# A change to a kernel

A Trainium2 kernel in raw Bass. Each change is traced through the code before it is run; then its result is given, and at the end why.

## The inputs

From the reference program:

~~~python
kernel_name = 'mk_xattn_ffn_d4_seqx_r8_612d60'
~~~

The reference program's inputs, by name, type and shape:

~~~text
x: float32 [8, 128, 128]
ctx_1024: float32 [8, 128, 128]
L0_xattn_wq_w: float32 [128, 128]
L0_xattn_wq_b: float32 [128]
L0_xattn_wk_w: float32 [128, 128]
L0_xattn_wk_b: float32 [128]
L0_xattn_wv_w: float32 [128, 128]
L0_xattn_wv_b: float32 [128]
L0_xattn_wo_w: float32 [128, 128]
L0_xattn_wo_b: float32 [128]
L0_ffn_Wg: float32 [128, 8]
L0_ffn_gamma: float32 [8, 128]
L0_ffn_beta: float32 [8, 128]
L0_ffn_W1: float32 [8, 128, 512]
L0_ffn_b1: float32 [8, 512]
L0_ffn_W2: float32 [8, 512, 128]
L0_ffn_b2: float32 [8, 128]
L1_xattn_Wk: float32 [128, 128]
L1_xattn_bk: float32 [128]
L1_xattn_Wv: float32 [128, 128]
L1_xattn_bv: float32 [128]
L1_xattn_Wq: float32 [16, 128, 128]
L1_xattn_bq: float32 [16, 128]
L1_xattn_Wo: float32 [2048, 128]
L1_xattn_bo: float32 [128]
L1_xattn_Wg: float32 [128, 512]
L1_xattn_bg: float32 [512]
L1_xattn_Wl: float32 [128, 512]
L1_xattn_bl: float32 [512]
L1_xattn_Wm: float32 [512, 128]
L1_xattn_bm: float32 [128]
L1_xattn_g1: float32 [128]
L1_xattn_b1: float32 [128]
L1_xattn_g2: float32 [128]
L1_xattn_b2: float32 [128]
L1_ffn_Wg: float32 [128, 16]
L1_ffn_bg: float32 [16]
L1_ffn_bias: float32 [16]
L1_ffn_W1: float32 [16, 128, 256]
L1_ffn_b1: float32 [16, 256]
L1_ffn_W2: float32 [16, 256, 128]
L1_ffn_b2: float32 [16, 128]
L2_xattn_Wq: float32 [128, 128]
L2_xattn_bq: float32 [128]
L2_xattn_Wk: float32 [128, 128]
L2_xattn_bk: float32 [128]
L2_xattn_Wv: float32 [128, 128]
L2_xattn_bv: float32 [128]
L2_xattn_Wo: float32 [128, 128]
L2_xattn_bo: float32 [128]
L2_ffn_router_w: float32 [8, 128]
L2_ffn_w_gate: float32 [8, 128, 512]
L2_ffn_w_up: float32 [8, 128, 512]
L2_ffn_w_down: float32 [8, 512, 128]
L3_xattn_w_sim: float32 [384]
L3_xattn_b_sim: float32 [1]
L3_xattn_W_qv: float32 [512, 128]
L3_xattn_b_qv: float32 [128]
L3_ffn_router_w: float32 [8, 128]
L3_ffn_router_b: float32 [8]
L3_ffn_w1: float32 [8, 128, 512]
L3_ffn_b1: float32 [8, 512]
L3_ffn_w2: float32 [8, 512, 128]
L3_ffn_b2: float32 [8, 128]
L3_ffn_gamma: float32 [128]
L3_ffn_beta: float32 [128]
~~~

## The kernel

This version passes the check below. Parts that the changes do not touch are left out, as marked.

~~~python
import concourse.bass as bass
from concourse import mybir
from contextlib import ExitStack
NB, P, D = 8, 128, 128
T = NB * P
H = 16
DH = D // H
E0, F0 = 8, 512
E1, F1 = 16, 256
E2, F2 = 8, 512
F3 = 512
FM = 512
# ... lines 13 to 22 left out
_place(COLS, [("bq0", 1), ("bk0", 1), ("gamma0", E0), ("beta0", E0 + 1), ("b1_0", E0 * F0 // P),
              ("bk1", 1), ("bq1", H), ("bg1", FM // P), ("bl1", FM // P), ("b1_1", E1 * F1 // P),
              ("bq2", 1), ("bk2", 1), ("w1s", 1), ("w2s", 1), ("w3s", 1), ("b1_3", F3 // P)])
_place(ROWS, [("bv0", D), ("bo0", D), ("bv1", D), ("bo1", D), ("bm1", D), ("g1", D), ("be1", D),
              ("g2", D), ("be2", D), ("bv2", D), ("bo2", D), ("b2_3", D), ("g3", D), ("be3", D),
              ("bqv", D), ("rbg", E1), ("rbias", E1), ("bsim", 1)])
_place(SQS, [("wq0", D), ("wk0", D), ("wv0", D), ("wo0", D), ("r0", E0), ("wk1", D), ("wv1", D),
             ("r1", E1), ("wq2", D), ("wk2", D), ("wv2", D), ("wo2", D), ("r2", E2), ("wqv", 4 * D)])
# ... lines 31 to 37 left out
def pipelined(eng, order, groups, iterations, close):
    for stage, n, back in stages(order, groups, True, False):
        stage(0, n)
    close()
    with eng.Fori(1, iterations) as it:
        for stage, n, back in stages(order, groups, True, True):
            stage(it - back, n)
        close()
    for stage, n, back in stages(order, groups, False, True):
        stage(iterations - 1, n)
    close()
class Steps:
    def __init__(self, eng, sem):
        self.eng, self.sem, self.n = eng, sem, 0
    def one(self):
        self.n += 1
        return 1
    def close(self):
# ... lines 56 to 59 left out
def build(nc, x_in, ctx_in, ctxT_in, cols_in, rows_in, sq_in, w0_in, w1q_in, w1o_in, w1m_in, w1_in,
# ... lines 61 to 68 left out
    with ctx:
        def sb(name, shape, dt=F32):
            return ctx.enter_context(nc.sbuf_tensor(name, shape, dt))
        def sem(name):
            return ctx.enter_context(nc.semaphore(name))
        x = sb("x_tok", [P, NB, D])
        xn = sb("xn_tok", [P, NB, D])
        xnT = sb("xn_feat", [D, T])
        ctxT = sb("ctx_feat", [D, T])
        kT = sb("keys_feat", [D, T])
        qT = sb("queries_feat", [D, T])
        iv = sb("values_ctx", [P, NB, D])
        mv = sb("values_state", [P, NB, D])
        xm = iv
        ctx_tok = mv
        att = sb("att_tok", [P, NB, D])
        attT = sb("att_feat", [D, T])
        prob = sb("probabilities", [P, 2, H, P])
        probT = sb("probabilities_keys", [P, 2, H, P])
        scratch = sb("scratch", [P, 10, 512])
        def part(at, **sizes):
# ... lines 90 to 96 left out
        v_wide = part(2, t=32)
        v_kept = part(4, t=32)
        qh = part(0, t=P)
        qmk = part(2, t=P)
        mva = part(4, t=D)
        heads = part(6, t=D)
        headsT = part(8, t=P)
        hT = sb("hidden", [P, 2, 4, 512])
        normed = sb("expert_input", [D, 2, T])
# ... lines 106 to 118 left out
        ident = sb("identity", [P, P])
# ... lines 120 to 150 left out
        batt = probT[0:NB, 1, 8, :]
        batt2 = probT[0:NB, 1, 9, :]
        bstat = sb("row_weights_stats", [NB, 4])
        batt_col = sb("row_weights", [P, NB])
        hc_bar = sb("hc_bar", [D, NB])
        def col(name, i=0, n=1):
            at = COLS[name][0] + i
            return cols[:, bass.ds(at, n)] if not isinstance(at, int) else cols[:, at:at + n]
# ... lines 159 to 161 left out
        def row_b(name):
            return row(name)[:, None, :].broadcast_to([P, NB, D])
        def w(name, i=0, n=None):
            at, size = SQS[name]
            return sq[:, at + i:at + i + (n or size)]
        bank = [ctx.enter_context(nc.psum_tensor(f"bank{i}", [P, 512], F32)) for i in range(8)]
        def b4(i):
            return bank[i][:, :].rearrange("p (a b) -> p a b", a=4)
# ... lines 170 to 183 left out
        dve_steps = sem("dve_steps")
# ... lines 185 to 194 left out
        qkv_ready_pool = sem("qkv_ready_pool")
        qk_ready = sem("qk_ready")
        qk_free = sem("qk_free")
        scores_done = sem("scores_done")
        neg_max_ready = sem("neg_max_ready")
        probs_ready = sem("probs_ready")
        probsT_done = sem("probsT_done")
# ... lines 202 to 209 stand in the diff
        keptT_done = sem("keptT_done")
        v_kept_ready = sem("v_kept_ready")
        att_ready = sem("att_ready")
        exps_done = sem("exps_done")
        scores_free = sem("scores_free")
        inverse_ready = sem("inverse_ready")
        turn_free = sem("turn_free")
# ... lines 217 to 249 left out
        w_in_free = [sem("w_in_free0"), sem("w_in_free1")]
        w_out_free = [sem("w_out_free0"), sem("w_out_free1")]
        y_done = sem("y_done")
        y_free = sem("y_free")
        result_ready = sem("result_ready")
        store_done = sem("store_done")
        x3_sim = sem("x3_sim")
# ... lines 257 to 267 stand in the diff
        x3_bexp = sem("x3_bexp")
        x3_b = sem("x3_b")
        x3_bT = sem("x3_bT")
        x3_bTe = sem("x3_bTe")
        x3_hc = sem("x3_hc")
        x3_feats = sem("x3_feats")
        x3_out = sem("x3_out")
# ... lines 275 to 279 left out
        class FFN:
# ... lines 281 to 283 left out
            def w1(self, part, sub, fc):
                return part[:, sub, fc * P:(fc + 1) * P]
            def up(self, part, sub, fc):
                at = self.FC * P + fc * P
                return part[:, sub, at:at + P]
# ... lines 289 to 303 left out
        def halves(eng, order, f, close, between={}, before_last=None):
# ... lines 305 to 310 left out
            close()
            if iterations > 1:
                with eng.Fori(1, iterations) as i:
                    for stage, n, back in stages(order, groups, True, True):
                        stage(i - back, n)
                    close()
# ... lines 317 to 320 left out
            close()
        @block.sync
        def _(sp):
# ... lines 324 to 328 left out
            sp.dma_start(rows[:, :], rows_in.broadcast_to([P, ROWS["end"]])).then_inc(rows_loaded, 16)
# ... lines 330 to 353 left out
            sp.dma_start(ctx_tok[:, :, :], ctx_in).then_inc(ctx_tok_loaded, 16)
            load_experts(w2_in, ffn2)
            load_weights(w3_in, ffn3, 0)
            for half in range(2):
                sp.wait_ge(result_ready, 1)
                sp.sem_inc(result_ready, -1)
                four = slice(4 * half, 4 * half + 4)
                sp.dma_start(out[:, four, :], x[:, four, :]).then_inc(store_done, 16)
            sp.wait_ge(store_done, 32)
        @block.gpsimd
        def _(pool):
            st = Steps(pool, pool_steps)
            pool.memset(ident[:, :], 0.0).then_inc(st.sem, st.one())
# ... lines 367 to 373 left out
            pool.affine_select(out=ident[:, :], in_=ident[:, :], compare_op=ALU.not_equal,
# ... lines 375 to 394 left out
            st.close()
            def inverse_roots(halves=(0, 1)):
                for half in halves:
                    four = slice(4 * half, 4 * half + 4)
                    pool.wait_ge(var_ready, 1)
                    pool.sem_inc(var_ready, -1)
                    pool.tensor_tensor(rstd[:, four], var_eps[:, four], neg_half[:, four], ALU.pow)\
                        .then_inc(rstd_ready, 1)
            def narrow_attention():
                pool.wait_ge(qkv_ready_pool, 1)
                pool.sem_inc(qkv_ready_pool, -1)
                def spread_queries_keys(it, n):
# ... lines 407 to 409 left out
                    for masked, keys in ((k_mask_hi, in_hi), (k_mask_lo, in_lo)):
                        pool.tensor_tensor(masked[:, n // 4, :, :],
                                           keys[:, 0, tok][:, None, :].broadcast_to([D, 4, P]),
                                           head_mask[:, :, None].broadcast_to([D, 4, P]), ALU.mult)\
# ... lines 414 to 423 left out
                def spread_values(it, n):
                    pool.wait_ge(v_free, 1)
                    pool.sem_inc(v_free, -1)
                    four = [P, 4, 4, 32]
                    v_b = iv[:, bass.ds(2 * it + n // 4, 1), :].rearrange("p b (j c) -> p (b j) c", j=4)
                    pool.tensor_tensor(v_wide[:, n // 4, :, :].rearrange("p (j i) c -> p j i c", j=4),
                                       v_b[:, :, None, :].broadcast_to(four),
                                       slot_mask[:, None, :, :].broadcast_to(four), ALU.mult)\
                        .then_inc(v_ready, 1)
                def normalise(it, n):
                    pool.wait_ge(inverse_ready, 1)
                    pool.sem_inc(inverse_ready, -1)
                    h = slice(4 * (n % 4), 4 * (n % 4) + 4)
                    pool.tensor_tensor(prob[:, n // 4, h, :], prob[:, n // 4, h, :],
                                       r[:, n // 4, h][:, :, None].broadcast_to([P, 4, P]), ALU.mult)\
# ... lines 439 to 442 left out
                pipelined(pool, [(spread_queries_keys, (0, 4), 0), (spread_values, (0, 4), 5),
                                 (normalise, range(8), 5)], 8, NB // 2, st.close)
# ... lines 445 to 448 left out
            def split_weights(f, sub):
                n = slice(0, f.in_columns())
# ... lines 451 to 454 left out
                pool.tensor_scalar(w_hi[:, sub, n], w_in[:, n], 1.0, None, ALU.mult)\
# ... lines 456 to 462 left out
                st.close()
# ... lines 464 to 510 left out
        def _(act):
            st = Steps(act, act_steps)
            def evacuate_transposed(dst, also=(), split=False):
                for half in range(2):
# ... lines 515 to 517 left out
                    act.activation(dst[:, tokens], bank[half][:, :], ACT.Copy).then_inc(st.sem, st.one())
# ... lines 519 to 554 left out
            def wide_attention():
# ... lines 556 to 560 left out
                def copy_headsT(it, n):
                    act.wait_ge(headsT_done, 1)
                    act.sem_inc(headsT_done, -1)
                    act.activation(headsT[:, n % 2, :, :], b4(5), ACT.Copy).then_inc(headsT_ready, 1)
# ... lines 565 to 613 left out
            for g in range(2):
# ... lines 615 to 622 left out
                act.sem_inc(x3_exp, 1)
# ... lines 624 to 632 left out
        def _(pe):
            def mm(o, l, rh, start=True, stop=True, **kw):
                return pe.matmul(o, l, rh, start=start, stop=stop, **kw)
# ... lines 636 to 736 left out
            def wide_attention():
                def queries(it, n):
                    pe.wait_ge(q_free, 1)
                    pe.sem_inc(q_free, -1)
                    for i in range(4):
                        m = mm(b4(0)[:, i, :], wq1[:, 4 * (n % 4) + i, :],
                               xnT[:, bass.ds((2 * it + n // 4) * P, P)])
                    m.then_inc(heads_q_done, 1)
                def scores(it, n):
                    pe.wait_ge(qh_ready, 1)
                    pe.sem_inc(qh_ready, -1)
                    for i in range(4):
                        mm(b4(1 + n % 2)[:, i, :], qh[:, n % 2, i, :],
                           kT[:, bass.ds((2 * it + n // 4) * P, P)])
# ... lines 751 to 754 left out
                    for i in range(4):
                        at = 4 * (n % 2) + i
                        m = mm(bank[7][:, at:at + 1], qmk[:, n % 2, i, :], ones[:, :])
                    m.then_inc(scores_done, 1)
                def turn(it, n):
                    pe.wait_ge(probs_ready, 1)
                    pe.sem_inc(probs_ready, -1)
                    for i in range(4):
                        t = pe.transpose(b4(3)[:, i, :], prob[:, 0, 4 * (n % 2) + i, :], ident[:, :])
                    t.then_inc(probsT_done, 1)
                def values(it, n):
                    pe.wait_ge(probsT_ready, 1)
                    pe.sem_inc(probsT_ready, -1)
                    for i in range(4):
                        m = mm(b4(4)[:, i, :], probT[:, 0, 4 * (n % 2) + i, :],
                               iv[:, bass.ds(2 * it + n // 4, 1), :].rearrange("p a b -> p (a b)"))
                    m.then_inc(pv_done, 1)
                def turn_heads(it, n):
                    pe.wait_ge(heads_ready, 1)
                    pe.sem_inc(heads_ready, -1)
                    for i in range(4):
                        t = pe.transpose(b4(5)[:, i, :], heads[:, n % 2, i, :], ident[:, :])
                    t.then_inc(headsT_done, 1)
                def output(it, n):
# ... lines 779 to 783 left out
                    for i in range(4):
                        h = 4 * (n % 4) + i
                        m = mm(bank[6][:, 0:D], headsT[:, n % 2, i, :], wo1[:, h, :],
# ... lines 787 to 792 left out
                pipelined(pe, [(queries, range(8), 0), (scores, range(8), 1), (output, range(8), 5),
# ... lines 794 to 801 left out
            def route(weight, experts, src):
                for b in range(NB):
                    m = mm(bank[7][:, b * experts:(b + 1) * experts], src[:, b * P:(b + 1) * P], weight)
                m.then_inc(router_done, 1)
            def turn_weights(experts):
                pe.wait_ge(cw_ready, 1)
                pe.sem_inc(cw_ready, -1)
                for b in range(NB):
                    t = pe.transpose(b4(6 + b // 4)[0:experts, b % 4, :], cw[:, b, 0:experts], ident[:, :])
                t.then_inc(cwT_done, 1)
            def bias_products(b2, experts):
# ... lines 813 to 815 left out
                for b in range(NB):
                    m = mm(b4(6 + b // 4)[:, b % 4, :], cwT[0:experts, b * P:(b + 1) * P], b2[0:experts, :])
# ... lines 818 to 820 left out
            def ffn(f, b2=None):
                def hidden(i, n):
# ... lines 823 to 831 left out
                    tokens = slice(half * 512, (half + 1) * 512)
                    for fc in range(f.FC):
# ... lines 834 to 838 left out
                        m = split_products(bank[at_bank][:, :],
                                           lambda part: f.w1((w_lo, w_hi)[part], sub, fc),
                                           lambda part: (in_lo, in_hi)[part][:, at, tokens], True, True)
                        if f.gated:
                            m = split_products(bank[3 + at_bank][:, :],
                                               lambda part: f.up((w_lo, w_hi)[part], sub, fc),
                                               lambda part: (in_lo, in_hi)[part][:, at, tokens],
                                               True, True)
                        m.then_inc(h_done, 1)
                def output(i, n):
# ... lines 849 to 856 left out
                    for t in range(4):
                        tokens = slice(t * P, (t + 1) * P)
                        for fc in range(f.FC):
                            m = mm(b4(f.output_bank(n))[:, t, :], hT[:, half, fc, tokens], f.w2(sub, fc),
# ... lines 861 to 878 left out
            project(w("wq0"), xnT, 6)
# ... lines 880 to 886 left out
            route(w("r0"), E0, xnT)
# ... lines 888 to 899 left out
            project(w("wk1"), xnT, 2)
            project_tok(w("wv1"), xnT, 4)
# ... lines 902 to 905 left out
            transpose_tiles(iv, norm_tok_ready)
# ... lines 907 to 912 left out
            route(w("r1"), E1, xnT)
# ... lines 914 to 919 left out
            project(w("wq2"), xnT, 6)
            pe.wait_ge(qkv_ready, 1)
            pe.sem_inc(qkv_ready, -1)
            narrow_attention(True)
            attention_output(w("wo2"))
            transpose_tiles(xn, norm_tok_ready)
            pe.wait_ge(feat_ready, 1)
            pe.sem_inc(feat_ready, -1)
            route(w("r2"), E2, xnT)
            ffn(ffn2)
# ... lines 930 to 968 stand in the diff
                m = mm(bank[2][:, 16 + b:17 + b], xn[:, b, :], batt_col[:, b:b + 1])
# ... lines 970 to 981 stand in the diff
            ffn(ffn3)
        @block.vector
        def _(dve):
            st = Steps(dve, dve_steps)
            def norm_stats(half, src, eps):
                batches = range(4 * half, 4 * half + 4)
                four = slice(4 * half, 4 * half + 4)
                dve.wait_ge(st.sem, st.n)
                for b in batches:
                    dve.bn_stats(stats[:, b, :], src[:, b, :]).then_inc(st.sem, st.one())
                dve.wait_ge(st.sem, st.n)
                for b in batches:
                    dve.bn_aggr(mean_var[:, b, :], stats[:, b, :]).then_inc(st.sem, st.one())
                dve.wait_ge(st.sem, st.n)
                dve.tensor_scalar(var_eps[:, four], mean_var[:, four, 1], eps, None, ALU.add)\
                    .then_inc(st.sem, st.one())
                dve.wait_ge(st.sem, st.n)
                dve.sem_inc(var_ready, 1)
            def norm_apply(half, src, dst, give=None, gamma=None, shift=None):
                batches = range(4 * half, 4 * half + 4)
                if gamma:
                    for b in batches:
                        dve.scalar_tensor_tensor(src[:, b, :], src[:, b, :], mean_var[:, b, 0:1],
                                                 row(gamma), ALU.subtract, ALU.mult)\
# ... lines 1006 to 1009 left out
                for b in batches:
                    if gamma:
                        dve.scalar_tensor_tensor(dst[:, b, :], src[:, b, :], rstd[:, b:b + 1], shift(b),
                                                 ALU.mult, ALU.add).then_inc(st.sem, st.one())
                    else:
                        dve.tensor_scalar(dst[:, b, :], src[:, b, :], mean_var[:, b, 0:1], rstd[:, b:b + 1],
                                          ALU.subtract, ALU.mult).then_inc(st.sem, st.one())
# ... lines 1017 to 1019 left out
            def norm_half(half, src, dst, eps, *args):
                norm_stats(half, src, eps)
                norm_apply(half, src, dst, *args)
            def norm_x():
                for half in range(2):
                    norm_stats(half, x, 1e-5)
# ... lines 1026 to 1029 left out
            def add_row_to_x(name):
                dve.tensor_tensor(x[:, :, :], x[:, :, :], row_b(name), ALU.add).then_inc(st.sem, st.one())
                dve.wait_ge(st.sem, st.n)
            def x_of(b):
                return x[:, b, :]
            def copy_projected(dst, at, bias, scale):
                for half in range(2):
                    dve.wait_ge(projected, 1)
                    dve.sem_inc(projected, -1)
                    dve.tensor_scalar(dst[:, half * 512:(half + 1) * 512], bank[at + half][:, :],
                                      col(bias), scale, ALU.add, ALU.mult).then_inc(st.sem, st.one())
            def split_keys():
                dve.wait_ge(st.sem, st.n)
                dve.tensor_copy(in_hi[:, 0, :], kT[:, :]).then_inc(st.sem, st.one())
                dve.wait_ge(st.sem, st.n)
                dve.tensor_tensor(in_lo[:, 0, :], kT[:, :], in_hi[:, 0, :], ALU.subtract)\
                    .then_inc(st.sem, st.one())
            def copy_values(dst, at, bias):
                for half in range(2):
                    dve.wait_ge(projected, 1)
                    dve.sem_inc(projected, -1)
                    dve.tensor_tensor(dst[:, 4 * half:4 * half + 4, :], b4(at + half),
                                      row(bias)[:, None, :].broadcast_to([P, 4, D]), ALU.add)\
                        .then_inc(st.sem, st.one())
            def narrow_attention(prune):
                def maxima(it, n):
# ... lines 1056 to 1059 left out
                    dve.tensor_reduce(neg_max[:, n, :], b4(n % 2), X_AX, ALU.max, negate=True)\
                        .then_inc(neg_max_ready, 1)
                def inverse_sums(it, n):
                    dve.wait_ge(exps_done, 1)
                    dve.sem_inc(exps_done, -1)
                    h = slice(4 * (n % 4), 4 * (n % 4) + 4)
                    dve.reciprocal(r[:, n // 4, h], z[:, n // 4, h]).then_inc(st.sem, st.one())
                    dve.wait_ge(st.sem, st.n)
                    dve.sem_inc(inverse_ready, 1)
                def copy_probsT(it, n):
# ... lines 1070 to 1072 left out
                    dve.tensor_copy(probT[:, n // 4, h:h + 4, :], b4(2 + n % 2)).then_inc(st.sem, st.one())
# ... lines 1074 to 1076 left out
                def copy_out(it, n):
# ... lines 1078 to 1081 left out
                    dve.tensor_copy(attT[:, bass.ds((2 * it + n // 4) * P, P)], bank[6 + n // 4][:, 0:P])\
# ... lines 1083 to 1085 left out
                def column_sums(it, n):
                    dve.wait_ge(probsT_copied, 1)
                    dve.sem_inc(probsT_copied, -1)
                    h = slice(4 * (n % 4), 4 * (n % 4) + 4)
                    dve.tensor_reduce(col_sum[:, n // 4, h], probT[:, n // 4, h, :], X_AX, ALU.add)\
# ... lines 1091 to 1094 left out
                def rank(it, n):
                    dve.wait_ge(ranked_done, 1)
                    dve.sem_inc(ranked_done, -1)
                    dve.tensor_scalar(ranked[:, 0:P], bank[5][0:H, P - 1::-1][:, 0:P], -1.0, None,
                                      ALU.mult).then_inc(st.sem, st.one())
# ... lines 1100 to 1117 left out
                def keep_values(it, n):
# ... lines 1119 to 1122 left out
                    dve.tensor_tensor(v_kept[:, n // 4, :, :], v_wide[:, n // 4, :, :],
                                      bank[5][:, 256:256 + H][:, :, None].broadcast_to([P, H, 32]), ALU.mult)\
# ... lines 1125 to 1128 left out
                if prune:
                    order = [(maxima, range(8), 0), (inverse_sums, range(8), 1), (rank, (3, 7), 5),
                             (keep_values, (3, 7), 6), (column_sums, range(8), 4), (copy_out, (3, 7), 8)]
                else:
                    order = [(maxima, range(8), 0), (inverse_sums, range(8), 1), (copy_out, (3, 7), 5),
                             (copy_probsT, range(8), 3)]
                st.close()
                pipelined(dve, order, 8, NB // 2, st.close)
                dve.sem_inc(att_ready, 1)
            def attention_output(bias):
                dve.tensor_tensor(x[:, :, :], x[:, :, :], row_b(bias), ALU.add).then_inc(st.sem, st.one())
                dve.wait_ge(st.sem, st.n)
                for half in range(2):
                    dve.wait_ge(y_attn_done, 1)
                    dve.sem_inc(y_attn_done, -1)
                    part = x[:, 4 * half:4 * half + 4, :]
                    dve.tensor_tensor(part, part, b4(2 + half), ALU.add).then_inc(st.sem, st.one())
                    norm_stats(half, x, 1e-5)
            def mlp_norm(half):
                norm_half(half, att, xm, 1e-6, norm_tok_ready, "g1", lambda b: row("be1"))
            def wide_attention():
                def queries(it, n):
# ... lines 1151 to 1153 left out
                    dve.tensor_tensor(qh[:, n % 2, :, :], b4(0),
                                      cols[:, at:at + 4][:, :, None].broadcast_to([P, 4, P]), ALU.add)\
# ... lines 1156 to 1160 left out
                def maxima(it, n):
                    dve.wait_ge(scores_done, 1)
                    dve.sem_inc(scores_done, -1)
                    own = bank[7][:, 4 * (n % 2):4 * (n % 2) + 4]
                    m = row_max[:, n % 2, :]
                    dve.tensor_reduce(m, b4(1 + n % 2), X_AX, ALU.max).then_inc(st.sem, st.one())
# ... lines 1167 to 1169 left out
                    dve.tensor_scalar(neg_max[:, n, :], m, -SC1, None, ALU.mult).then_inc(st.sem, st.one())
                    dve.wait_ge(st.sem, st.n)
                    dve.scalar_tensor_tensor(self_arg[:, n % 2, :], own, SC1, neg_max[:, n, :],
                                             ALU.mult, ALU.add).then_inc(st.sem, st.one())
# ... lines 1174 to 1176 left out
                def weights(it, n):
                    dve.wait_ge(probs_ready_dve, 1)
                    dve.sem_inc(probs_ready_dve, -1)
                    four = slice(4 * (n % 2), 4 * (n % 2) + 4)
                    total, inv = z[:, 1, four], r[:, 0, 4 * (n % 4):4 * (n % 4) + 4]
                    dve.tensor_tensor(total, z[:, 0, four], self_exp[:, n % 2, :], ALU.add)\
                        .then_inc(st.sem, st.one())
                    dve.wait_ge(st.sem, st.n)
                    dve.reciprocal(inv, total).then_inc(st.sem, st.one())
                    dve.wait_ge(st.sem, st.n)
                    dve.tensor_tensor(self_w[:, n % 2, :], self_exp[:, n % 2, :], inv, ALU.mult)\
# ... lines 1188 to 1190 left out
                def heads_out(it, n):
# ... lines 1192 to 1195 left out
                    for i in range(4):
                        dve.scalar_tensor_tensor(heads[:, n % 2, i, :], b4(4)[:, i, :],
                                                 r[:, 0, 4 * (n % 4) + i:4 * (n % 4) + i + 1],
                                                 mva[:, n % 2, i, :], ALU.mult, ALU.add)\
# ... lines 1200 to 1202 left out
                def residual(it, n):
                    if isinstance(it, int) and (it, n) == (NB // 2 - 1, 7):
                        mlp_norm(0)
                    dve.wait_ge(wo_done, 1)
                    dve.sem_inc(wo_done, -1)
                    b = bass.ds(2 * it + n // 4, 1)
                    dve.tensor_tensor(att[:, b, :], xn[:, b, :], bank[6][:, 0:D][:, None, :], ALU.add)\
                        .then_inc(st.sem, st.one())
# ... lines 1211 to 1218 stand in the diff
                lg = logits[:, :, 0:experts]
                dve.tensor_copy(lg, bank[7][:, 0:NB * experts].rearrange("p (b e) -> p b e", b=NB))\
                    .then_inc(st.sem, st.one())
                for bias in biases:
                    dve.wait_ge(st.sem, st.n)
                    dve.tensor_tensor(lg, lg, row(bias)[:, None, :].broadcast_to([P, NB, experts]), ALU.add)\
                        .then_inc(st.sem, st.one())
# ... lines 1226 to 1240 left out
                dve.tensor_scalar(w_a[:, :], gap_exp[:, :], 1.0, None, ALU.add).then_inc(st.sem, st.one())
                dve.wait_ge(st.sem, st.n)
                dve.reciprocal(w_a[:, :], w_a[:, :]).then_inc(st.sem, st.one())
                dve.wait_ge(st.sem, st.n)
                dve.tensor_tensor(w_b[:, :], w_a[:, :], gap_exp[:, :], ALU.mult).then_inc(st.sem, st.one())
                full = [P, NB, experts]
                number = expert_no[:, 0:experts][:, None, :].broadcast_to(full)
                for o, i, weight in ((cw, 0, w_a), (cw_b, 1, w_b)):
                    dve.wait_ge(st.sem, st.n)
                    dve.tensor_tensor(o[:, :, 0:experts], number,
                                      best_no[:, :, i:i + 1].broadcast_to(full), ALU.is_equal)\
                        .then_inc(st.sem, st.one())
                    dve.wait_ge(st.sem, st.n)
                    dve.tensor_tensor(o[:, :, 0:experts], o[:, :, 0:experts],
                                      weight[:, :, None].broadcast_to(full), ALU.mult)\
                        .then_inc(st.sem, st.one())
                dve.wait_ge(st.sem, st.n)
                dve.tensor_tensor(cw[:, :, 0:experts], cw[:, :, 0:experts], cw_b[:, :, 0:experts], ALU.add)\
# ... lines 1259 to 1262 left out
            def copy_weights(experts):
                dve.wait_ge(cwT_done, 1)
                dve.sem_inc(cwT_done, -1)
                for half in range(2):
                    dve.tensor_copy(cwT[0:experts, half * 512:(half + 1) * 512],
                                    bank[6 + half][0:experts, :]).then_inc(st.sem, st.one())
                dve.wait_ge(st.sem, st.n)
                dve.sem_inc(cwT_ready, 1)
            def add_biases():
                dve.wait_ge(bias_done, 1)
                dve.sem_inc(bias_done, -1)
                for half in range(2):
                    part = x[:, 4 * half:4 * half + 4, :]
                    dve.tensor_tensor(part, part, b4(6 + half), ALU.add).then_inc(st.sem, st.one())
                dve.wait_ge(st.sem, st.n)
                dve.sem_inc(bias_free, 1)
            def split_input():
                for half in range(2):
                    tokens = slice(half * 512, (half + 1) * 512)
                    dve.wait_ge(input_hi_ready, 1)
                    dve.sem_inc(input_hi_ready, -1)
                    dve.tensor_tensor(in_lo[:, 0, tokens], xnT[:, tokens], in_hi[:, 0, tokens],
                                      ALU.subtract).then_inc(input_ready, 1)
            def scaled_input(e, sub):
                for half in range(2):
                    tokens = slice(half * 512, (half + 1) * 512)
                    for part in (in_hi, normed):
                        dve.tensor_scalar(part[:, sub, tokens], kT[:, tokens], col("gamma0", e),
                                          col("beta0", e), ALU.mult, ALU.add).then_inc(st.sem, st.one())
                    dve.wait_ge(st.sem, st.n)
                    dve.tensor_tensor(in_lo[:, sub, tokens], normed[:, sub, tokens],
                                      in_hi[:, sub, tokens], ALU.subtract).then_inc(input_ready, 1)
            def ffn(f, finish, between={}, before_last=None):
                def gate(i, n):
                    half = n % 2
                    for fc in range(f.FC):
                        dve.wait_ge(g_done, 1)
                        dve.sem_inc(g_done, -1)
                        h, up = hT[:, half, fc, :], bank[3 + f.hidden_bank(n, fc)][:, :]
                        if f.up_bias:
                            dve.scalar_tensor_tensor(h, up, col(f.up_bias, fc), h, ALU.add, ALU.mult)\
                                .then_inc(h_ready, 1)
                        else:
                            dve.tensor_tensor(h, up, h, ALU.mult).then_inc(h_ready, 1)
                def next_input(i, n):
                    scaled_input(2 * i + n // 2 + 1, 1 - n // 2)
                def output(i, n):
# ... lines 1310 to 1313 left out
                    finish(2 * i + n // 2, n, b4(f.output_bank(n)))
# ... lines 1315 to 1321 left out
                st.close()
                halves(dve, order, f, st.close, between, before_last)
            def combine(e, n, ps):
                for t in range(4):
                    b = 4 * (n % 2) + t
                    dve.scalar_tensor_tensor(x[:, b, :], ps[:, t, :], cw[:, b, bass.ds(e, 1)],
                                             x[:, b, :], ALU.mult, ALU.add).then_inc(st.sem, st.one())
            def residual_into(dst):
                def finish(e, n, ps):
                    part = dst[:, 4 * n:4 * n + 4, :]
                    dve.tensor_tensor(part, part, ps, ALU.add).then_inc(st.sem, st.one())
# ... lines 1333 to 1339 left out
            copy_projected(kT, 2, "bk0", 1.0)
            copy_values(iv, 4, "bv0")
# ... lines 1342 to 1350 left out
            for half in range(2):
                norm_apply(half, x, xn, norm_tok_ready)
                norm_stats(half, xn, 1e-6)
# ... lines 1354 to 1358 left out
            def weights0():
                route(E0, [], give=[cw_ready])
                dve.tensor_tensor(cw_sum[:, :], w_a[:, :], w_b[:, :], ALU.add).then_inc(st.sem, st.one())
                dve.wait_ge(st.sem, st.n)
                for b in range(NB):
                    dve.scalar_tensor_tensor(x[:, b, :], xn[:, b, :], cw_sum[:, b:b + 1], x[:, b, :],
                                             ALU.mult, ALU.add).then_inc(st.sem, st.one())
# ... lines 1366 to 1370 left out
            copy_projected(kT, 2, "bk1", 1.0)
            copy_values(iv, 4, "bv1")
# ... lines 1373 to 1377 left out
            dve.tensor_tensor(xn[:, :, :], xn[:, :, :], row_b("bo1"), ALU.add).then_inc(st.sem, st.one())
# ... lines 1379 to 1383 left out
            add_row_to_x("be2")
            dve.tensor_tensor(mv[:, :, :], xm[:, :, :], row_b("bm1"), ALU.add).then_inc(st.sem, st.one())
# ... lines 1386 to 1395 left out
            copy_projected(kT, 2, "bk2", 1.0)
            copy_values(iv, 4, "bv2")
# ... lines 1398 to 1400 left out
            copy_projected(qT, 6, "bq2", SC0)
            dve.wait_ge(st.sem, st.n)
            dve.sem_inc(qkv_ready, 1)
            dve.sem_inc(qkv_ready_pool, 1)
            narrow_attention(True)
            attention_output("bo2")
            for half in range(2):
# ... lines 1408 to 1413 stand in the diff
            dve.tensor_scalar(qT[:, :], xnT[:, :], col("w3s"), col("w2s"), ALU.mult, ALU.add)\
# ... lines 1415 to 1420 stand in the diff
                four = slice(4 * g, 4 * g + 4)
                dve.tensor_reduce(m_sim[:, four], b4(g), X_AX, ALU.max).then_inc(st.sem, st.one())
                dve.wait_ge(st.sem, st.n)
                dve.tensor_scalar(neg_max[:, g, :], m_sim[:, four], -1.0, None, ALU.mult)\
# ... lines 1425 to 1430 stand in the diff
            dve.tensor_scalar(m_sim[:, :], m_sim[:, :], row("bsim"), None, ALU.add)\
                .then_inc(st.sem, st.one())
            dve.wait_ge(st.sem, st.n)
            dve.sem_inc(x3_m, 1)
            dve.wait_ge(x3_mT, 1)
            dve.sem_inc(x3_mT, -1)
            dve.tensor_copy(batt[:, :], bank[3][0:NB, 0:P]).then_inc(st.sem, st.one())
            dve.wait_ge(st.sem, st.n)
            dve.tensor_reduce(bstat[:, 0:1], batt[:, :], X_AX, ALU.max, negate=True)\
                .then_inc(st.sem, st.one())
# ... lines 1441 to 1446 stand in the diff
                dve.wait_ge(st.sem, st.n)
                dve.sem_inc(x3_te, 1)
            dve.wait_ge(x3_bexp, 1)
            dve.sem_inc(x3_bexp, -1)
            dve.reciprocal(bstat[:, 2:3], bstat[:, 1:2]).then_inc(st.sem, st.one())
# ... lines 1452 to 1479 stand in the diff
            dve.wait_ge(st.sem, st.n)
            dve.tensor_tensor(normed[:, 0, :], xnT[:, :], kT[:, :], ALU.mult).then_inc(st.sem, st.one())
            dve.tensor_tensor(normed[:, 1, :].rearrange("p (b t) -> p b t", b=NB),
                              xnT[:, :].rearrange("p (b t) -> p b t", b=NB),
                              hc_bar[:, :, None].broadcast_to([D, NB, P]), ALU.mult)\
# ... lines 1485 to 1496 stand in the diff
            dve.tensor_tensor(mv[:, :, :], xn[:, :, :], row_b("b2_3"), ALU.add).then_inc(st.sem, st.one())
            dve.wait_ge(st.sem, st.n)
            add_row_to_x("be3")
            def last_norm(half):
                norm_half(half, mv, x, 1e-5, result_ready, "g3", x_of)
            ffn(ffn3, residual_into(mv), {}, lambda: last_norm(0))
            last_norm(1)
def kernel(**inputs):
# ... lines 1505 to 1512 left out
    def weights(a):
# ... lines 1514 to 1528 left out
    sq = np.concatenate([
# ... lines 1530 to 1532 left out
        weights(g["L3_xattn_W_qv"][None])[0]], axis=1)
    arrays = {
# ... lines 1535 to 1538 left out
        "w0_in": np.concatenate([g["L0_ffn_W1"], weights(g["L0_ffn_W2"])], axis=2),
        "w1q_in": g["L1_xattn_Wq"].transpose(1, 0, 2),
        "w1o_in": g["L1_xattn_Wo"].reshape(H, D, D).transpose(1, 0, 2),
        "w1m_in": np.concatenate([g["L1_xattn_Wg"], g["L1_xattn_Wl"], weights(g["L1_xattn_Wm"][None])[0]], axis=1),
        "w1_in": np.concatenate([g["L1_ffn_W1"], weights(g["L1_ffn_W2"])], axis=2),
        "w2_in": np.concatenate([g["L2_ffn_w_gate"], g["L2_ffn_w_up"], weights(g["L2_ffn_w_down"])], axis=2),
        "w3_in": np.concatenate([g["L3_ffn_w1"][0], weights(g["L3_ffn_w2"][0:1])[0]], axis=1),
# ... lines 1546 to 1555 left out
~~~

## The check

Each version is built for the chip and then run in the instruction-level simulator with its race detector on. The run must end, and the outputs must be finite and agree with the reference within bounds. A version can fail by a data race, a semaphore race, a deadlock, NaN or inf, wrong values, a read of memory that it has not written, or a refusal by the build. The simulator fills memory that was never written with NaN and refuses most reads of bytes that still belong to an earlier tile.

## Change 1, to the kernel above

~~~diff
--- before.py
+++ after.py
@@ -202,8 +202,6 @@
         probsT_ready = sem("probsT_ready")
         out_done = sem("out_done")
         out_free = sem("out_free")
-        inv_ready = sem("inv_ready")
-        colsum_done = sem("colsum_done")
         colsum_ready = sem("colsum_ready")
         ranked_done = sem("ranked_done")
         kept_ready = sem("kept_ready")
@@ -257,11 +255,11 @@
         x3_sims = sem("x3_sims")
         x3_neg = sem("x3_neg")
         x3_exp = sem("x3_exp")
+        x3_own = sem("x3_own")
+        x3_prob = sem("x3_prob")
         x3_t = sem("x3_t")
         x3_te = sem("x3_te")
         x3_pv = sem("x3_pv")
-        x3_hq = sem("x3_hq")
-        x3_hqT = sem("x3_hqT")
         x3_m = sem("x3_m")
         x3_mT = sem("x3_mT")
         x3_arg = sem("x3_arg")
@@ -930,39 +928,44 @@
             transpose_tiles(xn, norm_tok_ready)
             pe.wait_ge(feat_ready, 1)
             pe.sem_inc(feat_ready, -1)
-            for b in range(NB):
-                m = mm(bank[2][:, b:b + 1], xnT[:, b * P:(b + 1) * P], col("w1s"))
             pe.wait_ge(x3_sim, 1)
             pe.sem_inc(x3_sim, -1)
             for b in range(NB):
                 m = mm(b4(b // 4)[:, b % 4, :], qT[:, b * P:(b + 1) * P], ctxT[:, b * P:(b + 1) * P])
                 if b % 4 == 3:
                     m.then_inc(x3_sims, 1)
+            for b in range(NB):
+                m = mm(bank[2][:, b:b + 1], xnT[:, b * P:(b + 1) * P], col("w1s"))
+            m.then_inc(x3_own, 1)
             pe.wait_ge(ctx_tok_loaded, 16)
             pe.wait_ge(x3_m, 1)
             pe.sem_inc(x3_m, -1)
             pe.transpose(bank[3][0:NB, 0:P], m_sim[:, :], ident[:, :]).then_inc(x3_mT, 1)
             for g in range(2):
-                pe.wait_ge(x3_exp, 1)
-                pe.sem_inc(x3_exp, -1)
+                pe.wait_ge(x3_prob, 1)
+                pe.sem_inc(x3_prob, -1)
                 for i in range(4):
                     t = pe.transpose(b4(4 + g)[:, i, :], prob[:, 0, 4 * g + i, :], ident[:, :])
                 t.then_inc(x3_t, 1)
+            def project_features(banks, features):
+                for b in range(NB):
+                    t = slice(b * P, (b + 1) * P)
+                    for i in features:
+                        m = mm(b4(banks + b // 4)[:, b % 4, :], feats[i][:, t], w("wqv", i * D, D),
+                               start=(i == features[0]), stop=(i == features[-1]))
+                    if b % 4 == 3:
+                        m.then_inc(x3_out, 1)
+            feats = (xnT, kT, normed[:, 0, :], normed[:, 1, :])
+            project_features(0, [0])
             for g in range(2):
                 pe.wait_ge(x3_te, 1)
                 pe.sem_inc(x3_te, -1)
                 for i in range(4):
-                    m = mm(b4(6 + g)[:, i, :], probT[:, 0, 4 * g + i, :], ctx_tok[:, 4 * g + i, :])
+                    m = mm(b4(6 + g)[:, i, :], ctx_tok[:, 4 * g + i, :], probT[:, 0, 4 * g + i, :])
                 m.then_inc(x3_pv, 1)
             pe.wait_ge(x3_b, 1)
             pe.sem_inc(x3_b, -1)
             pe.transpose(bank[3][:, 256:256 + NB], batt[:, :], ident[0:NB, 0:NB]).then_inc(x3_bT, 1)
-            for g in range(2):
-                pe.wait_ge(x3_hq, 1)
-                pe.sem_inc(x3_hq, -1)
-                for i in range(4):
-                    t = pe.transpose(b4(4 + g)[:, i, :], iv[:, 4 * g + i, :], ident[:, :])
-                t.then_inc(x3_hqT, 1)
             pe.wait_ge(x3_bTe, 1)
             pe.sem_inc(x3_bTe, -1)
             for b in range(NB):
@@ -970,12 +973,7 @@
             m.then_inc(x3_hc, 1)
             pe.wait_ge(x3_feats, 1)
             pe.sem_inc(x3_feats, -1)
-            for b in range(NB):
-                t = slice(b * P, (b + 1) * P)
-                for i, src in enumerate((xnT[:, t], kT[:, t], normed[:, 0, t], normed[:, 1, t])):
-                    m = mm(b4(b // 4)[:, b % 4, :], src, w("wqv", i * D, D), start=(i == 0), stop=(i == 3))
-                if b % 4 == 3:
-                    m.then_inc(x3_out, 1)
+            project_features(4, [1, 2, 3])
             transpose_tiles(xn, norm_tok_ready)
             pe.wait_ge(feat_ready, 1)
             pe.sem_inc(feat_ready, -1)
@@ -1211,8 +1209,8 @@
                     dve.wait_ge(st.sem, st.n)
                     dve.sem_inc(wo_free, 1)
                 st.close()
-                pipelined(dve, [(residual, (3, 7), 6), (heads_out, range(8), 4), (weights, range(8), 2),
-                                (queries, range(8), 0), (maxima, range(8), 1)], 8, NB // 2, st.close)
+                pipelined(dve, [(residual, (3, 7), 6), (heads_out, range(8), 4), (queries, range(8), 0),
+                                (weights, range(8), 2), (maxima, range(8), 1)], 8, NB // 2, st.close)
             def route(experts, biases, give=()):
                 dve.wait_ge(router_done, 1)
                 dve.sem_inc(router_done, -1)
@@ -1408,6 +1406,14 @@
                 norm_apply(half, x, xn, norm_tok_ready)
             split_input()
             ffn(ffn2, combine, {0: lambda: route(E2, [])}, next_norm)
+            def add_features(banks):
+                for half in range(2):
+                    dve.wait_ge(x3_out, 1)
+                    dve.sem_inc(x3_out, -1)
+                    part = x[:, 4 * half:4 * half + 4, :]
+                    dve.tensor_tensor(part, part, b4(banks + half), ALU.add).then_inc(st.sem, st.one())
+                    if banks == 4:
+                        norm_stats(half, x, 1e-5)
             norm_half(1, x, xn, 1e-5, norm_tok_ready)
             dve.wait_ge(feat_ready_dve, 1)
             dve.sem_inc(feat_ready_dve, -1)
@@ -1415,6 +1421,7 @@
                 .then_inc(st.sem, st.one())
             dve.wait_ge(st.sem, st.n)
             dve.sem_inc(x3_sim, 1)
+            add_row_to_x("bqv")
             for g in range(2):
                 dve.wait_ge(x3_sims, 1)
                 dve.sem_inc(x3_sims, -1)
@@ -1425,6 +1432,8 @@
                     .then_inc(st.sem, st.one())
                 dve.wait_ge(st.sem, st.n)
                 dve.sem_inc(x3_neg, 1)
+            dve.wait_ge(x3_own, 1)
+            dve.sem_inc(x3_own, -1)
             dve.tensor_tensor(m_sim[:, :], m_sim[:, :], bank[2][:, 0:NB], ALU.add)\
                 .then_inc(st.sem, st.one())
             dve.wait_ge(st.sem, st.n)
@@ -1441,6 +1450,15 @@
             dve.wait_ge(st.sem, st.n)
             dve.sem_inc(x3_arg, 1)
             for g in range(2):
+                dve.wait_ge(x3_exp, 1)
+                dve.sem_inc(x3_exp, -1)
+                four = slice(4 * g, 4 * g + 4)
+                dve.reciprocal(r[:, 0, four], z[:, 0, four]).then_inc(st.sem, st.one())
+                dve.wait_ge(st.sem, st.n)
+                dve.tensor_tensor(prob[:, 0, four, :], prob[:, 0, four, :],
+                                  r[:, 0, four][:, :, None].broadcast_to([P, 4, P]), ALU.mult)\
+                    .then_inc(x3_prob, 1)
+            for g in range(2):
                 dve.wait_ge(x3_t, 1)
                 dve.sem_inc(x3_t, -1)
                 dve.tensor_copy(probT[:, 0, 4 * g:4 * g + 4, :], b4(4 + g)).then_inc(st.sem, st.one())
@@ -1452,28 +1470,17 @@
             dve.wait_ge(st.sem, st.n)
             dve.tensor_scalar(batt[:, :], batt2[:, :], bstat[:, 2:3], None, ALU.mult)\
                 .then_inc(st.sem, st.one())
-            dve.reciprocal(r[:, 0, 0:NB], z[:, 0, 0:NB]).then_inc(st.sem, st.one())
             dve.wait_ge(st.sem, st.n)
             dve.sem_inc(x3_b, 1)
+            dve.wait_ge(x3_bT, 1)
+            dve.sem_inc(x3_bT, -1)
+            dve.tensor_copy(batt_col[:, :], bank[3][:, 256:256 + NB]).then_inc(st.sem, st.one())
+            dve.wait_ge(st.sem, st.n)
+            dve.sem_inc(x3_bTe, 1)
             for g in range(2):
                 dve.wait_ge(x3_pv, 1)
                 dve.sem_inc(x3_pv, -1)
-                four = slice(4 * g, 4 * g + 4)
-                dve.tensor_tensor(iv[:, four, :], b4(6 + g),
-                                  r[:, 0, four][:, :, None].broadcast_to([P, 4, D]), ALU.mult)\
-                    .then_inc(st.sem, st.one())
-                dve.wait_ge(st.sem, st.n)
-                dve.sem_inc(x3_hq, 1)
-            dve.wait_ge(x3_bT, 1)
-            dve.sem_inc(x3_bT, -1)
-            dve.tensor_copy(batt_col[:, :], bank[3][:, 256:256 + NB]).then_inc(st.sem, st.one())
-            dve.wait_ge(st.sem, st.n)
-            dve.sem_inc(x3_bTe, 1)
-            for g in range(2):
-                dve.wait_ge(x3_hqT, 1)
-                dve.sem_inc(x3_hqT, -1)
-                dve.tensor_copy(kT[:, g * 512:(g + 1) * 512], bank[4 + g][:, :]).then_inc(st.sem, st.one())
-            add_row_to_x("bqv")
+                dve.tensor_copy(kT[:, g * 512:(g + 1) * 512], bank[6 + g][:, :]).then_inc(st.sem, st.one())
             dve.wait_ge(x3_hc, 1)
             dve.sem_inc(x3_hc, -1)
             dve.tensor_copy(hc_bar[:, :], bank[2][:, 16:16 + NB]).then_inc(st.sem, st.one())
@@ -1485,12 +1492,8 @@
                 .then_inc(st.sem, st.one())
             dve.wait_ge(st.sem, st.n)
             dve.sem_inc(x3_feats, 1)
-            for half in range(2):
-                dve.wait_ge(x3_out, 1)
-                dve.sem_inc(x3_out, -1)
-                part = x[:, 4 * half:4 * half + 4, :]
-                dve.tensor_tensor(part, part, b4(half), ALU.add).then_inc(st.sem, st.one())
-                norm_stats(half, x, 1e-5)
+            add_features(0)
+            add_features(4)
             for half in range(2):
                 norm_apply(half, x, xn, norm_tok_ready)
             split_input()
~~~

### Trace

1. Hunks in order.
- Semaphore names: `inv_ready`, `colsum_done`, `x3_hq`, `x3_hqT` go; `x3_own`, `x3_prob` come.
- PE: own-similarity matmuls into `bank[2][:, 0:8]` move behind the similarity matmuls and increment `x3_own`. The probability transposes now wait on `x3_prob`. `project_features(0, [0])` writes banks 0 and 1. The value product swaps its operands into banks 6 and 7. The `iv` transposes go. `project_features(4, [1, 2, 3])` writes banks 4 and 5.
- Vector: `queries` and `weights` swap in the wide-attention order.
- Vector: `add_features` is new; `add_row_to_x("bqv")` moves earlier; a wait on `x3_own` is added; `prob` is scaled in place; the `batt_col` copy moves up; `kT` is copied from banks 6 and 7; `add_features(0)` and `add_features(4)` replace one loop over banks 0 and 1.

2. Removed names. Printed waits and increments of `x3_hq` and `x3_hqT` all go in the same diff, on both engines. `inv_ready` and `colsum_done` have no printed use; unprinted lines cannot be judged.

3. Own similarities. Does the vector engine read bank 2 too early? The last of eight matmuls carries `m.then_inc(x3_own, 1)`, and matmuls complete in order. The reader follows `dve.wait_ge(x3_own, 1)`. While PE writes bank 2, VectorE and ScalarE work on banks 0 and 1, so no collision arises there. The later matmuls into columns 16 to 23 come behind `x3_bTe`, after the bank 2 read was waited for before `x3_m`.

4. Probabilities. For g=0, `four` is 0:4. `dve.wait_ge(x3_exp, 1)`, then the reciprocal of `z[:, 0, 0:4]` into `r`, then `dve.wait_ge(st.sem, st.n)`, then the product with `.then_inc(x3_prob, 1)`. For g=1, `four` is 4:8, which is disjoint. PE consumes `x3_prob` once per g and transposes `prob[:, 0, 4g+i]`. The former consumer of `x3_exp` on PE is gone, so two increments meet two decrements. The ScalarE lines just before its increment are partly unprinted. Operands are SBUF fp32 with a broadcast of `[P, 4, P]`; legal.

5. `project_features(0, [0])`. Are banks 0 and 1 still being read? VectorE reduced them before `x3_neg`; ScalarE's exponentials precede `x3_exp`, hence `x3_prob`, which PE awaited twice. The single feature gives start and stop both true. At b=3 and b=7 `x3_out` rises, to 2. `xnT` was awaited through `feat_ready`. The AP entries for `kT` and `normed` are only named here, not read.

6. Value product. Stationary `ctx_tok` is [keys, D], moving `probT` is [keys, queries], so the result is [D, queries], the layout that `kT` needs. Rows of `prob` were divided before transposing, so each query column is normalised. g=0 fills bank 6, copied to columns 0:512; g=1 bank 7 to 512:1024. The values agree with the former path of scaling then transposing.

7. Deadlock. Vector order: `x3_own`, `x3_mT`, `x3_exp` twice, `x3_t` twice, `x3_bexp`, `x3_bT`, `x3_pv` twice, `x3_hc`, then `x3_out` four times. PE order: `x3_m`, `x3_prob` twice, projection 0, `x3_te` twice, `x3_b`, `x3_bTe`, `x3_feats`, projection 4. Each PE wait is served by a vector instruction standing before the vector's next dependent wait: `x3_b` precedes the wait on `x3_bT`, and `x3_bTe` precedes `x3_pv`, which does not need it. No cycle.

8. `kT` and the features. Both `kT` copies and the `hc_bar` copy are followed by `dve.wait_ge(st.sem, st.n)` before `normed[:, 0, :]` is formed. `x3_feats` comes after a further wait. Banks 4 and 5 were copied into `probT` and awaited before `x3_te`, so the second projection can overwrite them.

9. `add_row_to_x("bqv")`. It follows the wait before `x3_sim`, so the norm's reads of `x` are past; it closes with its own wait. No printed instruction between there and `add_features` touches `x`.

10. `x3_out` counts. Projection 0 contributes 2, projection 4 contributes 2. PE starts projection 4 only after `x3_feats`; the value may run 2, 1, then up again, but the first two increments have already happened when the vector arrives. Four decrements return it to 0; the third wait cannot pass without projection 4.

11. `add_features` on `x`. By hand, with s = `st.n` on entry:
- banks=0, half=0: writes `x[:, 0:4, :]`, step s+1.
- banks=0, half=1: writes `x[:, 4:8, :]`, step s+2. `if banks == 4` is false, so `norm_stats` and its waits are skipped.
- banks=4, half=0: waits on `x3_out` only, then `dve.tensor_tensor(part, part, b4(banks + half), ALU.add)` reads and rewrites `x[:, 0:4, :]`.
Does anything order this read behind the write at s+1? No `dve.wait_ge(st.sem, st.n)` stands between. Could the `x3_out` wait do so transitively? PE's third increment depends on `x3_feats`, which the vector raised before `add_features(0)`; so no. Program order remains, but the Trainium skill's vector-engine page says the pipeline flush does not make a same-engine read after write safe and that a semaphore is the ordering. That page also measures one intervening vector operation as removing stale data, so values may survive on silicon; the s+2 instruction is such an operation. That is timing and not a semaphore order.

12. Does the second half suffer too? In banks=4, half=0, `norm_stats` begins with `dve.wait_ge(st.sem, st.n)`, which covers s+2 before half=1 is added. Only half 0 is exposed. The deleted loop touched each half once, after `add_row_to_x` with its wait, so this dependency is new.

13. Wide order. `queries(n)` now issues before `weights(n-2)`. `queries` writes `qh`; `weights` writes `z`, `r` and `self_w`, disjoint in the printed lines. `queries` waits for PE's queries stage, which stands first in PE's order. Some lines are left out, and nothing printed fails.

14. Weighing. Semaphore counts, bank ownership, layouts and the wait graph hold. The one unclosed access is the second addition into `x[:, 0:4, :]`, a read after write and a write after write with no semaphore between, present on every schedule. The race detector is expected to report it. The residual doubt is whether vector program order with one instruction between counts as ordering there; the values would then be right.

Verdict before the run: it fails with a data race (chance of passing: 24 in 100).

### Result

The version failed with a data race.

~~~text
RaceCondition: Single-core race (core 0)
READ(x_tok) without proper synchronization with prior op WRITE(x_tok) which is DVE instruction #1496, but this READ is only synchronized with DVE instructions through #1495.
Prior Instruction I-8049 : DVE TensorTensor out=[dt.float32@x_tok_set:[[1024, 128], [1, 512]]] in=[dt.float32@x_tok_set:[[1024, 128], [1, 512]], dt.float32@bank0_set:[[512, 128], [1, 512]]] op=AluOpType.add  update:S[dve_steps]++1
Current Instruction I-8055 : DVE TensorTensor out=[dt.float32@x_tok_set:[[1024, 128], [1, 512]]] in=[dt.float32@x_tok_set:[[1024, 128], [1, 512]], dt.float32@bank4_set:[[512, 128], [1, 512]]] op=AluOpType.add  update:S[dve_steps]++1
~~~

## Trying a fix

Step 11 found this: #1496 is its s+1, the bank 0 addition into `x[:, 0:4, :]`; the bank 4 addition reads it, synchronized only through #1495. A wait on `dve_steps` between the two `add_features` calls covers both halves.

~~~diff
--- before.py
+++ after.py
@@ -1494,4 +1494,5 @@
             dve.sem_inc(x3_feats, 1)
             add_features(0)
+            dve.wait_ge(st.sem, st.n)
             add_features(4)
             for half in range(2):
~~~

The wait counts both additions of the first call, so the read and rewrite of either half of `x` come after them. Those additions need only `x3_out` from projection 0, already under way without further vector work, so no cycle arises, and no count changes. A second fault could still stand behind the first in the last norm or `ffn3`, but their lines are unchanged and each half is awaited in `norm_stats`. Chance of passing: 92 in 100.

The patched version passed the check.

The run confirms that the wait removes the reported race and that no second fault shows in the check; the patched version was not run on a chip. The patch cures the fault and keeps all of the change. The wait is slightly wider than the fault needs: the first half of `add_features(4)` now also waits for the addition into `x[:, 4:8, :]`, which it does not read. No run tested the `queries` and `weights` swap alone.

## Why change 1 failed

The message shows the missing synchronization, and the Trainium skill's page "VectorE: DVE Perf Modes" says that the pipeline flush does not make a same-engine read after write safe: for these two vector instructions a wait or an explicit drain is needed, and program order does not supply it. In the kernel before the change each half got one addition, after `add_row_to_x` and its own wait.

Chip: unclear, not run. One vector operation, the half 1 addition, stands between the two accesses.

The trace in hindsight. The forecast was right. Steps 11 and 12 decided it, and both hold: the exposed access is the second addition into half 0, and the wait that opens `norm_stats` clears half 1.

Step 10 states without its reason: "the first two increments have already happened when the vector arrives". No earlier vector wait names `x3_out`, but the waits on `x3_pv` carry it: projection 0 precedes the value products in PE order and matmuls complete in order, so the claim holds.

Steps 2 and 4 leave unprinted lines open. Step 13 rests partly on left-out lines; the patched version keeps that order and passes, which settles it for the check. The doubt in step 14, whether program order suffices, is settled for the checker.

To carry over. When a vector instruction reads or rewrites bytes that an earlier vector instruction wrote, check that a semaphore wait that covers that write, or an explicit drain, stands between the two. When one update of a buffer becomes two calls, check this for each part of the buffer, since a wait inside a condition may not run in every call.
